# A change to a kernel

A Trainium2 kernel in Tile. Each change is traced through the code before it is run; then its result is given, and at the end why.

## The inputs

From the reference program:

~~~python
kernel_name = 'mk_xattn_ffn_d2_seqx_r8_22d154'
~~~

The reference program's inputs, by name, type and shape:

~~~text
x: float32 [32, 56, 256]
ctx_2048: float32 [32, 1500, 256]
mask_BxS2_bk0: bool [32, 1500]
L0_xattn_decay: float32 []
L0_xattn_W_in: float32 [256, 256]
L0_xattn_b_in: float32 [256]
L0_xattn_W_out: float32 [256, 256]
L0_xattn_b_out: float32 [256]
L0_xattn_gamma: float32 [256]
L0_xattn_beta: float32 [256]
L0_ffn_gate_w: float32 [16, 256]
L0_ffn_w_gate: float32 [16, 176, 256]
L0_ffn_w_up: float32 [16, 176, 256]
L0_ffn_w_down: float32 [16, 256, 176]
L1_ffn_gate_w: float32 [2, 256]
L1_ffn_w_gate: float32 [2, 1024, 256]
L1_ffn_w_up: float32 [2, 1024, 256]
L1_ffn_w_down: float32 [2, 256, 1024]
~~~

## The kernel

This version passes the check below. Parts that the changes do not touch are left out, as marked.

~~~python
from contextlib import ExitStack
import concourse.bass as bass
import concourse.tile as tile
from concourse import mybir
from concourse.masks import make_identity
# ... lines 6 to 11 stand in the diff
AX = mybir.AxisListType
ET = mybir.EngineType
PSUM = bass.MemoryType.PSUM
DRAM = bass.MemoryType.DRAM
P = 128
B, S, D, T = 32, 56, 256, 1500
KD = D // P
NP = B // 2
TOK = 2 * S
NM, JM = 3, 4
NCH = NM * JM
TS = (T - P * JM) // (NM - 1)
TD = P * JM - TS
Q = 32
NE = D // Q
CW = NCH * D
NRING, NXTRA = 5, 4
E0, F0, K0 = 16, 176, 6
E1, F1 = 2, 1024
NQ1 = 4
NU1 = E1 * NQ1
# ... lines 33 to 39 stand in the diff
NB0 = (B * S * K0 + E0 * (P - 1)) // P
NY1 = 3
NB1 = B * S // P + 1
WP = 2 * D + 2
EPS = 1e-5
BIG = 1e30
GONE = -3e38
JW = 3
WIN = P * JW
LATE = T - WIN
SPAN = 2048
FAR = 1 << 17
ISC = 1.0 / 16.0
@with_exitstack
def xattn_ffn_kernel(
    ctx: ExitStack,
    tc: tile.TileContext,
    x: bass.AP,
    cx: bass.AP,
# ... lines 59 to 62 left out
    w_out: bass.AP,
    b_out: bass.AP,
    gamma: bass.AP,
    beta: bass.AP,
    gw0: bass.AP,
    wg0: bass.AP,
    wu0: bass.AP,
    wd0: bass.AP,
    gw1: bass.AP,
    wg1: bass.AP,
    wu1: bass.AP,
    wd1: bass.AP,
    out: bass.AP,
):
    nc = tc.nc
    V, A, PE, G = nc.vector, nc.scalar, nc.tensor, nc.gpsimd
    const = ctx.enter_context(tc.tile_pool(name="const", bufs=1))
    small = ctx.enter_context(tc.tile_pool(name="small", bufs=4))
    at2 = ctx.enter_context(tc.tile_pool(name="at2", bufs=2))
# ... lines 82 to 87 stand in the diff
    cxf = cx.rearrange("b t d -> (b t) d")
    ident = const.tile([P, P], F32, name="ident")
    make_identity(nc, ident)
    ones = const.tile([P, P], F32, name="ones")
    G.memset(ones, 1.0)
    before = const.tile([P, P], F32, name="before")
    G.memset(before, 1.0)
    G.affine_select(
        out=before, in_=before, compare_op=ALU.is_gt, fill=0.0,
        base=0, pattern=[[1, P]], channel_multiplier=-1,
    )
    eps = const.tile([P, 1], F32, name="eps")
    G.memset(eps, EPS)
    valid = const.tile([P, 1], F32, name="valid")
    V.tensor_reduce(
        valid, ident.rearrange("p (h s) -> p h s", s=64)[:, :, 0:S], AX.XY, ALU.add
    )
    row = const.tile([P, 1], F32, name="row")
    V.tensor_reduce(row, before, AX.X, ALU.add)
# ... lines 107 to 112 left out
    V.tensor_scalar(far, valid, -float(FAR), float(FAR - 1), ALU.mult, ALU.add)
    e16 = const.tile([P, E0], F32, name="e16")
    V.tensor_tensor_scan(e16, ones[:, 0:E0], ones[:, 0:E0], -1.0, ALU.mult, ALU.add)
    ids = const.tile([P, NP], F32, name="ids")
    V.tensor_scalar(ids, e16, float(P), row, ALU.mult, ALU.add)
    i128 = const.tile([1, NB1], F32, name="i128")
# ... lines 119 to 121 left out
    V.tensor_scalar(i128, i128, float(P), None, ALU.mult)
    xr = const.tile([P, NP, D], F32, name="xr")
    G.memset(xr, 0.0)
    gw0_sb = const.tile([P, KD, E0], F32, name="gw0_sb")
    gw1_sb = const.tile([P, KD, E1], F32, name="gw1_sb")
    sel = const.tile([P, NP, E0], F32, name="sel")
    pos = const.tile([P, NP, E0], F32, name="pos")
    lvl = const.tile([P, NP, E0], F32, name="lvl")
    idx = const.tile([P, NB0], I32, name="idx")
    ei = const.tile([1, P], I32, name="ei")
# ... lines 132 to 137 stand in the diff
    slots = [ring[:, i, :].rearrange("p (j d) -> p j d", d=D) for i in range(NRING)]
    def load_ctx(b, c):
        nc.sync.dma_start(
            out=c.rearrange("p (m j) d -> p m (j d)", j=JM),
            in_=bass.AP(cx.tensor, b * T * D, [[JM * D, P], [TS * D, NM], [1, JM * D]]),
        )
    def start_of(b):
        return nc.sync.value_load(starts[0:1, b : b + 1], min_val=0, max_val=LATE)
    def window(p, h):
        j = (2 * p + h) % 4 * JW
        return slots[p // 2 if p < 8 else p // 2 + 1][:, j : j + JW, :]
    def load_window(b):
        nc.sync.dma_start(
            out=window(b // 2, b % 2).rearrange("p j d -> p (j d)"),
            in_=cxf[bass.ds(start_of(b) + b * T, WIN), :].rearrange("(p j) d -> p (j d)", j=JW),
        )
    def stats(src):
        st = small.tile([P, 6], F32, tag="st", name="st")
        mv = small.tile([P, 4], F32, tag="mv", name="mv")
        V.bn_stats(out=st, in_=src)
        V.bn_aggr(out=mv[:, 0:2], in_=st)
        return mv
    def inverse_root(dst, var):
        A.activation(dst, var, AF.Ln, bias=eps)
        A.activation(dst, dst, AF.Exp, scale=-0.5)
    def turned_rows(pool, ps, tag, xn):
        tp = ps.tile([P, 512], F32, tag=tag, name="tp")
# ... lines 165 to 182 left out
    def w0_down_pieces():
        half = E0 // 2
        for e in range(half):
            for c in range(2):
                r = 0
                while r < H0:
# ... lines 189 to 192 left out
                    yield lambda r=r, n=n, e=e, o=o, f=f, k=k: nc.sync.dma_start(
# ... lines 194 to 197 left out
    with tc.tile_pool(name="p1", bufs=1) as p1, tc.tile_pool(name="p3", bufs=3) as p3, tc.tile_pool(
        name="xn", bufs=4
    ) as xnp, tc.tile_pool(name="z", bufs=4) as zp, tc.tile_pool(name="p1_ps", bufs=5, space=PSUM) as ps, tc.tile_pool(
        name="p1_acc", bufs=2, space=PSUM
    ) as psa, tc.tile_pool(name="p1_own", bufs=1, space=PSUM) as pso, ExitStack() as p1x:
# ... lines 203 to 249 left out
        cr = ps.tile([P, 512], F32, tag="ps", name="cr")
# ... lines 251 to 258 left out
        cf = ps.tile([P, 512], F32, tag="ps", name="cf")
# ... lines 260 to 291 left out
            wp = ps.tile([P, 512], F32, tag="ps", name="wp")
# ... lines 293 to 299 left out
            wp = ps.tile([P, 512], F32, tag="ps", name="wp")
# ... lines 301 to 308 left out
        cp = ps.tile([P, 512], F32, tag="ps", name="cp")
# ... lines 310 to 313 left out
        vp = ps.tile([P, 512], F32, tag="ps", name="vp")
        for e in range(KD):
            PE.matmul(
                vp[:, 0:D], lhsT=bcol[:, e : e + 1].to_broadcast([P, P]), rhs=wout_sb[:, e, :],
# ... lines 318 to 321 left out
        A.copy(cvec, vp[0:1, 0:D])
# ... lines 323 to 326 left out
        V.tensor_copy(t3[:, 1:2], lower)
        V.memset(t3[:, 2:3], 1.0)
        takes = p1.tile([3, P], F32, name="takes")
        tk = ps.tile([P, 512], F32, tag="ps", name="tk")
        PE.transpose(tk[0:3, 0:P], t3, ident)
# ... lines 332 to 337 stand in the diff
        iota = p1.tile([P, P], F32, name="iota")
        V.tensor_tensor_scan(iota, ones, ones, 0.0, ALU.mult, ALU.add)
        i99 = p2.tile([P, 2, NB0], F32, name="i99")
        V.tensor_scalar(i99[:, 0, :], iota[:, 0:NB0], -float(NOT), None, ALU.add)
        om = p2.tile([P, 4], F32, name="om")
        V.tensor_reduce(
            om[:, 1:2], ident.rearrange("p (g o l) -> p g o l", o=2, l=NLP)[:, :, 1, :], AX.XY,
            ALU.add,
        )
        V.tensor_scalar(om[:, 0:1], om[:, 1:2], -1.0, 1.0, ALU.mult, ALU.add)
        for o in range(2):
            V.tensor_scalar(om[:, 2 + o : 3 + o], om[:, o : o + 1], 0.5, -0.5, ALU.mult, ALU.add)
        for o in (1, 0):
# ... lines 351 to 357 stand in the diff
        V.tensor_scalar(row1, row, 1.0, None, ALU.add)
        base0 = p1.tile([P, E0], F32, name="base0")
        V.memset(base0, 0.0)
        zc = {}
        st = p1.tile([P, NP, 6], F32, name="sts")
        mva = p1.tile([P, NP, 2], F32, name="mva")
        rsa = p1.tile([P, NP], F32, name="rsa")
        def first_stats(o):
            for p in range(o, o + 4):
                V.bn_stats(out=st[:, p, :], in_=xr[:, p, :])
                V.bn_aggr(out=mva[:, p, :], in_=st[:, p, :])
            inverse_root(rsa[:, o : o + 4], mva[:, o : o + 4, 1])
        def first_rows(o):
            for p in range(o, o + 2):
                zc[p] = zp.tile([P, D], F32, tag="z", name="z")
                G.tensor_scalar(
                    zc[p], xr[:, p, :], mva[:, p, 0:1], rsa[:, p : p + 1],
                    ALU.subtract, ALU.mult,
# ... lines 376 to 381 left out
        def sum_in_columns(p):
            sp = ps.tile([P, 512], F32, tag="ps", name="sp")
# ... lines 384 to 394 left out
            sT = ps.tile([P, 512], F32, tag="ps", name="sT")
# ... lines 396 to 402 left out
            bp = ps.tile([P, 512], F32, tag="ps", name="bp")
            PE.matmul(bp[:, 0:D], lhsT=takes, rhs=sm, start=True, stop=True)
            keep(p, bp=bp)
        def first_norm(p):
            V.tensor_tensor(zc[p], zc[p], pend[p]["bp"][:, 0:D], ALU.add)
            mv = stats(zc[p])
            inverse_root(mv[:, 2:3], mv[:, 1:2])
            keep(p, mv=mv)
        def residual(p):
            mv = pend[p]["mv"]
# ... lines 413 to 417 left out
        def second_root(p):
            mv = pend[p]["mv"]
            inverse_root(mv[:, 2:3], mv[:, 1:2])
        def second_norm(p):
            mv = pend[p]["mv"]
            xn = xnp.tile([P, D], F32, tag="xn", name="xn")
# ... lines 424 to 431 left out
        def gate(p):
            lp = ps.tile([P, 512], F32, tag="ps", name="lp")
# ... lines 434 to 454 left out
            rk = ps.tile([P, 512], F32, tag="ps", name="rk")
# ... lines 456 to 462 left out
        def places(p):
# ... lines 464 to 468 left out
            off = small.tile([P, E0], F32, tag="off", name="off")
            V.scalar_tensor_tensor(
                off, lvl[:, p, :], -float(P), pos[:, p, :], ALU.mult, ALU.add
            )
            V.scalar_tensor_tensor(off, off, 1.0, sel[:, p, :], ALU.add, ALU.mult)
            v = vals[:, p % 2]
            V.tensor_tensor(
                v[:, :, 0, :], e16.unsqueeze(1).to_broadcast([P, E0, NLP]),
                lvl[:, p, :].unsqueeze(2).to_broadcast([P, E0, NLP]), ALU.is_equal,
            )
            V.reciprocal(nm[:, 1:2], nm[:, 1:2])
            V.scalar_tensor_tensor(
                v[:, :, 1, :], v[:, :, 0, :], nm[:, 1:2],
                pr.unsqueeze(2).to_broadcast([P, E0, NLP]), ALU.mult, ALU.mult,
            )
            A.activation(v[:, :, 0, :], v[:, :, 0, :], AF.Copy, scale=ids[:, p : p + 1])
# ... lines 485 to 491 stand in the diff
                off[:, 0:n].unsqueeze(2).to_broadcast([P, n, P]), ALU.is_equal,
            )
            for i in range(n, NE):
                G.tensor_scalar(oh[:, i, :], iota, off[:, i : i + 1], None, ALU.is_equal)
            pend[p].setdefault("hots", []).append(oh)
        def busy(n):
            for _ in range(n):
                d = psa.tile([P, 512], F32, tag="acc", name="d")
                PE.matmul(
                    d, lhsT=ident, rhs=slots[B % NRING][:, 0:2, :].rearrange("p j d -> p (j d)"),
                    start=True, stop=True,
                )
        def sorted_in(p, h=None):
            t = pend[p]
            for e in range(E0) if h is None else range(NE * h, NE * h + NE):
                c, g = divmod(e, 4)
                PE.matmul(
                    owned[Q * g : Q * g + Q, c, :],
                    lhsT=vals[:, p % 2, e].rearrange("p o l -> p (o l)"),
# ... lines 511 to 528 left out
        V.tensor_tensor_reduce(
            out=seen, in0=at_t, in1=mrow, scale=1.0, scalar=0.0, op0=ALU.mult, op1=ALU.max,
            accum_out=ends[:, 0:1],
        )
        V.tensor_scalar(at_t, at_t, -1.0, float(SPAN + 1), ALU.mult, ALU.add)
        V.tensor_tensor_reduce(
            out=seen, in0=at_t, in1=mrow, scale=1.0, scalar=0.0, op0=ALU.mult, op1=ALU.max,
            accum_out=ends[:, 1:2],
# ... lines 537 to 630 left out
        bp = ps.tile([P, 512], F32, tag="ps", name="bp")
# ... lines 632 to 653 left out
        bl = ps.tile([P, 512], F32, tag="ps", name="bl")
# ... lines 655 to 660 left out
        ex = p2.tile([P, 1], F32, name="ex")
# ... lines 662 to 668 left out
        ep = ps.tile([P, 512], F32, tag="ps", name="ep")
# ... lines 670 to 674 left out
    def expert_blocks(nb, nq, f, w, ei, wk, ptr, pgu, pht, py, rows_of, done, ahead, wgt=None, side=None):
# ... lines 676 to 680 left out
        xT, at, hs, hT, y = {}, {}, {}, {}, {}
# ... lines 682 to 701 left out
        def turn(i, u):
            tp = pht.tile([P, 512], F32, tag="ht", name="tp")
            a = hs.pop((i, u))
            for c in range(2):
                PE.transpose(tp[0:h, c * P : (c + 1) * P], a[:, c * h : (c + 1) * h], ident)
            hT[i, u] = wk.tile([h, 2 * P], F32, tag="hT", name="hT")
            V.tensor_copy(hT[i, u], tp[0:h, 0 : 2 * P])
        def down(i, u):
# ... lines 710 to 718 left out
            if u == nq - 1:
                done(i, y.pop(i))
        xb = {i: rows_of(i) for i in range(min(ahead, nb))}
        xT[0] = turned_rows(wk, ptr, "tr", xb.pop(0))
        if side:
            side(-1)
        for t in range(len(units) + 2):
            if t < len(units):
                gate_up(*units[t])
            if 0 <= t - 1 < len(units):
                turn(*units[t - 1])
            if t < len(units) and units[t][1] == nq // 2 and units[t][0] + 1 < nb:
                i = units[t][0] + 1
                if i + ahead - 1 < nb:
                    xb[i + ahead - 1] = rows_of(i + ahead - 1)
                xT[i] = turned_rows(wk, ptr, "tr", xb.pop(i))
            if t >= 2:
                down(*units[t - 2])
            if side:
# ... lines 738 to 769 stand in the diff
        yield lambda: V.tensor_scalar(i, v.bitcast(I32), 1, None, ALU.logical_shift_right)
        yield lambda: V.tensor_scalar(i, i, -1.0, float(0x5F3759DF), ALU.mult, ALU.add)
        c = small.tile([P, 1], F32, tag="nw", name="c")
        for _ in range(3):
# ... lines 774 to 823 stand in the diff
    with tc.manual_schedule(
# ... lines 825 to 831 stand in the diff
    ) as pht, tc.tile_pool(name="f0_y", bufs=2, space=PSUM) as py:
        zrow = rt.tile([P, WP], F32, name="zrow")
        G.memset(zrow, 0.0)
        G.memset(zrow[:, WP - 1 : WP], float(FAR))
        def rows_of(i):
            xb = xbp.tile([P, D], F32, tag="xb", name="xb")
            G.indirect_dma_start(
                out=xb, out_offset=None, in_=xn0,
                in_offset=bass.IndirectOffsetOnAxis(ap=idx[:, i : i + 1], axis=0),
            )
            return xb
        def done(i, y):
            yb = wk.tile([P, D], F32, tag="yb", name="yb")
            A.copy(yb, y[:, 0:D])
            nc.sync.dma_start(out=ys0[i * P : (i + 1) * P, :], in_=yb)
        ra = rt.tile([P, NP, E0], F32, name="ra")
        rt1 = rt.tile([P, NP, E0], F32, name="rt1")
        t8s = rt.tile([P, NP, 8], F32, name="t8s")
        def ways(a, b):
            n = b - a
            q = slice(a, b)
            def over(t):
                return t.unsqueeze(1).to_broadcast([P, n, E0])
            for l in range(levels_of(b - 1)):
                yield lambda l=l: V.scalar_tensor_tensor(
                    rt1[:, q] if l else ra[:, q], lvl[:, q], float(l), over(slot[:, l, :]),
                    ALU.is_equal, ALU.mult,
                )
                if l:
                    yield lambda: V.tensor_tensor(ra[:, q], ra[:, q], rt1[:, q], ALU.add)
            yield lambda: V.tensor_tensor(ra[:, q], ra[:, q], lvl[:, q], ALU.subtract)
            yield lambda: V.scalar_tensor_tensor(
                ra[:, q], ra[:, q], float(P), pos[:, q], ALU.mult, ALU.add
            )
            yield lambda: V.scalar_tensor_tensor(
                ra[:, q], ra[:, q], 1.0 - P, sel[:, q], ALU.add, ALU.mult
            )
# ... lines 869 to 880 stand in the diff
            for k in range(KD):
                PE.matmul(
                    gdp[:, k * P : (k + 1) * P], lhsT=gcol[:, k : k + 1].to_broadcast([P, P]),
                    rhs=ident, start=True, stop=True,
                )
# ... lines 886 to 894 stand in the diff
                        next_ = ways_.pop(0)
# ... lines 896 to 941 stand in the diff
    def load_w1():
        for m, w in ((0, wg1), (1, wu1)):
            for k in range(KD):
                nc.sync.dma_start(
                    out=w1_sb[:, :, (2 * k + m) * fq : (2 * k + m + 1) * fq],
                    in_=w[:, k, :].rearrange("p (e f) -> p e f", f=fq),
                )
        nc.sync.dma_start(
            out=w1_sb[:, :, 2 * KD * fq : W1].rearrange("p e (c d) -> p e c d", d=D),
            in_=wd1.rearrange("p (e c) d -> p e c d", c=2),
        )
    so = ctx.enter_context(tc.tile_pool(name="so", bufs=1))
# ... lines 954 to 1019 stand in the diff
            op = po.tile([P, 512], F32, tag="op", name="op")
            for j in range(JW):
                for h in range(2):
                    PE.matmul(
                        op[64 * h : 64 * h + 64, 0:D],
                        lhsT=pT[:, j, 64 * h : 64 * h + 64], rhs=window(p, h)[:, j, :],
                        start=(j == 0), stop=(j == JW - 1),
                    )
            return op
        GP = 4
        dd = so.tile([P, NP], F32, name="dd")
        cum = so.tile([P, GP + 1, E1], F32, name="cum")
        G.memset(cum, 0.0)
        pay = {}
        def sort_rows(p, op, nb):
            pay[p] = payp.tile([P, WP], F32, tag="pay", name="pay")
# ... lines 1036 to 1045 stand in the diff
                gx, pay[p][:, 0:D], 1.0, gd, ALU.mult, ALU.mult, accum_out=dd[:, p : p + 1]
            )
        def sort_four(o):
            d = dd[:, o : o + GP]
            s = small.tile([P, GP, E1], F32, tag="s1", name="s1")
            V.tensor_scalar(s[:, :, 0], d, 0.0, valid, ALU.is_ge, ALU.mult)
            V.tensor_scalar(s[:, :, 1], s[:, :, 0], valid, None, ALU.subtract)
            w = small.tile([P, GP], F32, tag="w1", name="w1")
            V.scalar_tensor_tensor(w, d, -1.0, d, ALU.mult, ALU.min)
            A.activation(w, w, AF.Exp)
            V.tensor_scalar(w, w, 1.0, None, ALU.add)
            V.reciprocal(w, w)
            for i in range(GP):
                V.tensor_tensor(cum[:, i + 1, :], cum[:, i, :], s[:, i, :], ALU.add)
                A.copy(pay[o + i][:, 2 * D : 2 * D + 1], w[:, i : i + 1])
            return s
        def sort_rank(s, ps, tag):
            rk = ps.tile([P, 512], F32, tag=tag, name="rk")
# ... lines 1064 to 1095 left out
        def order_of_blocks():
            n0 = ppt.tile([P, 512], F32, tag="pt", name="n0")
# ... lines 1098 to 1100 left out
            V.scalar_tensor_tensor(
                blk1[:, 0:NY1], blk1[:, 0:NY1], fr[:, 0:1], ones[:, 0:NY1], ALU.is_le, ALU.mult,
                accum_out=fr[:, 1:2],
# ... lines 1104 to 1113 left out
            V.tensor_scalar(idx1, blk1, float(P), row, ALU.mult, ALU.add)
            V.tensor_scalar(
                e1i[:, 0:NY1], e16[0:1, 0:NY1], fr[0:1, 1:2], float(NQ1 * W1), ALU.is_ge, ALU.mult
            )
        def experts_of_rest(ps, tag):
            n0 = ps.tile([P, 512], F32, tag=tag, name="n0")
            PE.matmul(n0[0:1, 0:1], lhsT=ones[:, 0:1], rhs=cum[:, 0, 0:1], start=True, stop=True)
            V.tensor_copy(fr[0:1, 0:1], n0[0:1, 0:1])
            late = blk1[0:1, NY1:NB1]
            V.tensor_scalar(late, late, float(P), fr[0:1, 0:1], ALU.mult, ALU.is_ge)
            V.tensor_scalar(e1i[:, NY1:NB1], late, float(NQ1 * W1), None, ALU.mult)
        def rows_of1(i, pool, tag):
            xb1[i] = pool.tile([P, WP], F32, tag=tag, name="xb1")
            g = G.indirect_dma_start(
                out=xb1[i], out_offset=None, in_=xs1,
                in_offset=bass.IndirectOffsetOnAxis(ap=idx1[:, i : i + 1], axis=0),
            )
            if i < NY1:
# ... lines 1132 to 1198 stand in the diff
        name="f1_ht", bufs=2, space=PSUM
    ) as pht, tc.tile_pool(name="f1_y", bufs=2, space=PSUM) as py:
# ... lines 1201 to 1207 stand in the diff
            if t == 1:
                sort_place(*four[0], sort_rank(four.pop()[1], ptr, "tr"))
            if t == 2:
                experts_of_rest(ptr, "tr")
            i = t // NQ1 + 2
            if t % NQ1 == 1 and i >= NY1 and i < NB1:
                rows_of1(i, wk, "xb1")
        def done1(i, y):
            xb = xb1.pop(i)
            ti = wk.tile([P, 1], I32, tag="ti", name="ti")
            V.tensor_copy(ti, xb[:, WP - 1 : WP])
# ... lines 1219 to 1222 left out
            loose("out", G.indirect_dma_start(
                out=of, out_offset=bass.IndirectOffsetOnAxis(ap=ti[:, 0:1], axis=0),
                in_=ob, in_offset=None, bounds_check=B * S - 1, oob_is_err=False,
            ))
        expert_blocks(
            NB1, NQ1, F1, w1_sb.rearrange("p e w -> p (e w)"), e1i,
            wk, ptr, pgu, pht, py, lambda i: xb1[i][:, 0:D], done1, 1, None, side1,
        )
    with tc.If(nc.values_load(bad[0:1, 0:1], min_val=0, max_val=1)), tc.tile_pool(
        name="g", bufs=2
    ) as gp, tc.tile_pool(name="g1", bufs=1) as g1, tc.tile_pool(
        name="g_tr", bufs=2, space=PSUM
    ) as ptr, tc.tile_pool(name="g_gu", bufs=2, space=PSUM) as pgu, tc.tile_pool(
        name="g_y", bufs=1, space=PSUM
    ) as py:
        def normal(src):
            mv = stats(src)
            inverse_root(mv[:, 2:3], mv[:, 1:2])
            xn = gp.tile([P, D], F32, tag="xn", name="xn")
            V.tensor_scalar(xn, src, mv[:, 0:1], mv[:, 2:3], ALU.subtract, ALU.mult)
            return xn
        for p in range(NP):
            mu = g1.tile([P, T], U8, tag="mu", name="mu")
# ... lines 1246 to 1251 stand in the diff
            V.tensor_scalar(mf, mu, BIG, -BIG, ALU.mult, ALU.add)
            rows = [(c, min(P, T - c * P)) for c in range(NCH)]
            cs = []
            for h in range(2):
                c_ = g1.tile([P, NCH, D], F32, tag=f"c{h}", name="c_")
# ... lines 1257 to 1264 left out
                cs.append(c_)
                for c, n in rows:
                    tp = ptr.tile([P, 512], F32, tag="tr", name="tp")
                    for k in range(KD):
                        PE.transpose(
                            tp[:, k * P : k * P + n], c_[0:n, c, k * P : (k + 1) * P], ident[0:n, 0:n]
# ... lines 1271 to 1274 left out
                    sp = pgu.tile([P, 512], F32, tag="gu", name="sp")
                    half = slice(64 * h, 64 * h + 64)
# ... lines 1277 to 1284 left out
            mx = small.tile([P, 5], F32, tag="mx", name="mx")
            nb = small.tile([P, 3], F32, tag="nb", name="nb")
# ... lines 1287 to 1294 left out
            for c, n in rows:
                tp = ptr.tile([P, 512], F32, tag="tr", name="tp")
                PE.transpose(tp[0:n, 0:P], sc[:, c * P : c * P + n], ident)
                pT = gp.tile([P, P], F32, tag="pT", name="pT")
                A.copy(pT[0:n], tp[0:n, 0:P])
                for h in range(2):
                    half = slice(64 * h, 64 * h + 64)
# ... lines 1302 to 1307 left out
            xn = normal(x2)
# ... lines 1309 to 1321 left out
            for u in range(NU1):
# ... lines 1323 to 1334 left out
                tp = ptr.tile([P, 512], F32, tag="tr", name="tp")
# ... lines 1336 to 1351 left out
def kernel(**inputs):
# ... lines 1353 to 1382 left out
    for name, v in feeds:
        v = np.ascontiguousarray(v)
        arrays[f"in_{name}"] = v
        args.append(
            nc.dram_tensor(
# ... lines 1388 to 1390 left out
    args.append(nc.dram_tensor("out_0", (B, S, D), F32, kind="ExternalOutput").ap())
# ... lines 1392 to 1395 left out
~~~

## The check

Each version is built for the chip and then run in the instruction-level simulator with its race detector on. The run must end, and the outputs must be finite and agree with the reference within bounds. A version can fail by a data race, a semaphore race, a deadlock, NaN or inf, wrong values, a read of memory that it has not written, or a refusal by the build. The simulator fills memory that was never written with NaN and refuses most reads of bytes that still belong to an earlier tile. Tile gives a tile its slot at its first write; tiles of one tag take their slots in the order in which the code first writes them, while other ready work may be reordered; a deadlock over slots is found when the kernel is built. The race detector takes semaphore waits and drains, with what follows from them, as order. Queue order serves between TensorE's matmuls and transposes, except in the row-tile case below; on another engine it does not order a compute instruction's write after an earlier compute instruction's read, whatever the distance. It also counts as data races, when nothing orders them, two engines on one PSUM bank and 32-partition quadrant, reads included; two matmuls from different row tiles of one tiling mode into one bank and quadrant; and two Pool instructions in which different Q7 cores both read or both write the same 16 partitions, the cores being counted from each operand's start partition. A wait on an engine's compute instruction covers its earlier compute instructions. Most reads of SBUF or PSUM bytes last written under another tensor's name are refused, padding included.

## Change 1, to the kernel above

~~~diff
--- before.py
+++ after.py
@@ -6,6 +6,7 @@
 from concourse._compat import with_exitstack
 F32 = mybir.dt.float32
 U8 = mybir.dt.uint8
+BF16 = mybir.dt.bfloat16
 I32 = mybir.dt.int32
 AF = mybir.ActivationFunctionType
 ALU = mybir.AluOpType
@@ -33,7 +34,6 @@
 H0 = F0 // 2
 W0 = 2 * KD * F0 + 2 * D
 W1 = 2 * KD * (F1 // NQ1) + 2 * D
-NE0 = 5
 NL = B * S // P
 NLP = Q // 2
 NOT = 4 * P
@@ -82,6 +82,7 @@
     dram = ctx.enter_context(tc.tile_pool(name="scratch", bufs=1, space=DRAM))
     ctx.enter_context(tc.manual_schedule(engines={ET.PE, ET.DVE, ET.Activation, ET.SP}))
     xn0 = dram.tile([NP * P, D], F32, name="xn0")
+    xr0 = dram.tile([NP * P, D], F32, name="xr0")
     ys0 = dram.tile([NB0 * P, D], F32, name="ys0")
     xs1 = dram.tile([NB1 * P, WP], F32, name="xs1")
     of = out.rearrange("b s d -> (b s) d")
@@ -132,6 +133,12 @@
     wgt = const.tile([P, NB0], F32, name="wgt")
     slot = const.tile([P, NL, E0], F32, name="slot")
     back = const.tile([P, NP, K0], I32, name="back")
+    early = const.tile([P, NP, K0], I32, name="early")
+    terms = const.tile([P, WIN], BF16, name="terms")
+    G.memset(terms, 0.0)
+    pick = const.tile([P, B], BF16, name="pick")
+    V.tensor_copy(pick, ident[:, 0:B])
+    mvq = const.tile([P, NP, 4], F32, name="mvq")
     starts = const.tile([1, B], I32, name="starts")
     bad = const.tile([1, 1], I32, name="bad")
     ring = const.tile([P, NRING, CW], F32, name="ring")
@@ -332,6 +339,7 @@
         V.tensor_copy(takes, tk[0:3, 0:P])
         p0.close()
         p2 = p1x.enter_context(tc.tile_pool(name="p2", bufs=1))
+        ohp = p1x.enter_context(tc.tile_pool(name="oh", bufs=2))
         lev = p2.tile([P, NL, E0], F32, name="lev")
         for l in range(NL):
             G.memset(lev[:, l, :], float(l * P))
@@ -351,7 +359,7 @@
             V.tensor_scalar(
                 i99[:, o, :], i99[:, 0, :], om[:, o : o + 1], om[:, 2 + o : 3 + o], ALU.mult, ALU.add
             )
-        vals = at2.tile([P, NE * P], F32, tag="xn", bufs=1, name="vals")
+        vals = p2.tile([P, NE * P], F32, name="vals")
         vals = vals.rearrange("p (i e o l) -> p i e o l", i=2, e=E0, o=2)
         owned = pso.tile([P, 4, P], F32, name="owned")
         row1 = p2.tile([P, 1], F32, name="row1")
@@ -485,7 +493,7 @@
             keep(p, off=off)
         def ones_at(p, h):
             off = pend[p]["off"][:, NE * h : NE * h + NE]
-            oh = at2.tile([P, NE, P], F32, tag="xq", name="oh")
+            oh = ohp.tile([P, NE, P], F32, tag="oh", name="oh")
             n = NE // 2 if h and p < NP - 1 else NE
             V.tensor_tensor(
                 oh[:, 0:n], iota.unsqueeze(1).to_broadcast([P, n, P]),
@@ -738,32 +746,22 @@
                 side(t)
     def levels_of(p):
         return (TOK * (p + 1) - 1) // P + 1
-    def results(pool, p, n, i):
-        g = pool.tile([P, K0 // 2, D], F32, tag="g", name="g")
-        for k in range(K0 // 2):
-            G.indirect_dma_start(
-                out=g[:, k, :], out_offset=None, in_=ys0[0 : n * P, :],
-                in_offset=bass.IndirectOffsetOnAxis(
-                    ap=back[:, p, 3 * i + k : 3 * i + k + 1], axis=0
-                ),
-            )
+    def blocks_by(p):
+        rows = -(-TOK * (p + 1) * K0 * 7 // (E0 * 6))
+        return E0 * (-(-rows // P))
+    soon = [p for p in range(NP) if blocks_by(p) <= NB0 - E0]
+    NS = len(soon)
+    def result(pool, p, k, n, at):
+        g = pool.tile([P, D], F32, tag="g", name="g")
+        G.indirect_dma_start(
+            out=g, out_offset=None, in_=ys0[0 : n * P, :],
+            in_offset=bass.IndirectOffsetOnAxis(ap=at[:, p, k : k + 1], axis=0),
+        )
         return g
-    def added(p, g):
-        G.tensor_tensor(g[0], g[0], g[1], ALU.add)
-        G.tensor_tensor(g[0][:, 0, :], g[0][:, 0, :], g[0][:, 1, :], ALU.add)
-        G.tensor_tensor(g[0][:, 0, :], g[0][:, 0, :], g[0][:, 2, :], ALU.add)
-        G.tensor_tensor(xr[:, p, :], xr[:, p, :], g[0][:, 0, :], ALU.add)
-    def half_added(p, g, on):
-        for k in (1, 2):
-            on.tensor_tensor(g[:, 0, :], g[:, 0, :], g[:, k, :], ALU.add)
-        on.tensor_tensor(xr[:, p, :], xr[:, p, :], g[:, 0, :], ALU.add)
-    def stats1(src):
-        mv = stats(src)
-        V.tensor_scalar(mv[:, 3:4], mv[:, 0:1], -1.0, None, ALU.mult)
-        return mv
-    def roots(mv):
-        inverse_root(mv[:, 2:3], mv[:, 1:2])
-        A.activation(mv[:, 3:4], mv[:, 3:4], AF.Copy, scale=mv[:, 2:3])
+    def stats_into(mv, src):
+        st = small.tile([P, 6], F32, tag="st", name="st")
+        V.bn_stats(out=st, in_=src)
+        V.bn_aggr(out=mv[:, 0:2], in_=st)
     def roots_by_steps(mv):
         v, y, i = mv[:, 1:2], mv[:, 2:3], mv[:, 2:3].bitcast(I32)
         yield lambda: V.tensor_scalar(v, v, EPS, None, ALU.add)
@@ -774,50 +772,40 @@
             yield lambda: V.tensor_scalar(c, y, y, v, ALU.mult, ALU.mult)
             yield lambda: V.tensor_scalar(c, c, -0.5, 1.5, ALU.mult, ALU.add)
             yield lambda: V.tensor_scalar(y, y, c, None, ALU.mult)
-        yield lambda: V.tensor_scalar(mv[:, 3:4], mv[:, 3:4], y, None, ALU.mult)
+        yield lambda: V.scalar_tensor_tensor(
+            mv[:, 3:4], mv[:, 0:1], -1.0, y, ALU.mult, ALU.mult
+        )
+    def roots_of(a, b):
+        inverse_root(mvq[:, a:b, 2], mvq[:, a:b, 1])
+        V.scalar_tensor_tensor(
+            mvq[:, a:b, 3], mvq[:, a:b, 0], -1.0, mvq[:, a:b, 2], ALU.mult, ALU.mult
+        )
     def normed(dst, src, mv):
         A.activation(dst, src, AF.Identity, bias=mv[:, 3:4], scale=mv[:, 2:3])
-    def query_rows(p, mv):
-        xn = at2.tile([P, NE * P], F32, tag="xn", bufs=1, name="xn")
-        normed(
-            xn.rearrange("p (e a q) -> p e a q", a=4, q=Q),
-            xr[:, p, :].rearrange("p (e q) -> p e q", q=Q).unsqueeze(2).to_broadcast([P, NE, 4, Q]),
-            mv,
-        )
+    def query_rows(p, pool):
+        xn = pool.tile([P, D], F32, tag="xq_n", bufs=2, name="xn")
+        normed(xn, xr[:, p, :], mvq[:, p])
         return xn
-    def queries(pool, ps, tag, xn, half, xq=None):
-        if xq is None:
-            xq = pool.tile([P, NE, P], F32, tag="xq", name="xq")
+    def queries(p, pool, ps, tag, xn):
         tp = ps.tile([P, 512], F32, tag=tag, name="tp")
-        for i in range(NE // 2):
-            e = NE // 2 * half + i
+        for k in range(KD):
+            PE.transpose(tp[:, k * P : (k + 1) * P], xn[:, k * P : (k + 1) * P], ident)
+        xqs[p] = pool.tile([P, KD, P], F32, tag="xq", bufs=2, name="xq")
+        A.activation(
+            xqs[p].rearrange("p k c -> p (k c)"), tp[:, 0:D], AF.Copy, scale=ISC
+        )
+    def turn(p, i, ps, tag, on):
+        h, k = divmod(i, KD)
+        tp = ps.tile([P, 512], F32, tag=tag, name="tp")
+        for j in range(JW):
             PE.transpose(
-                tp[:, i * P : (i + 1) * P],
-                xn[:, e * P : e * P + P], ident,
-            )
-        A.copy(xq[:, NE // 2 * half : NE // 2 * (half + 1), :].rearrange("p e c -> p (e c)"), tp)
-        return xq
-    mvq, xqs = {}, {}
-    mus, cTs = {}, {}
-    def mask_terms(p):
-        mus[p] = at2.tile([P, WIN], U8, tag="mu", bufs=3, name="mu")
-        for h in range(2):
-            nc.sync.dma_start(
-                out=mus[p][64 * h : 64 * h + 64, :],
-                in_=mask[2 * p + h, bass.ds(start_of(2 * p + h), WIN)].partition_broadcast(64),
-            )
-    def turn(p, pool=None):
-        if pool:
-            cT = pool.tile([P, 2 * JW, NE, Q], F32, tag="cT", bufs=2, name="cT")
-        else:
-            n = 2 * JW * p
-            cT = slots[4][:, n : n + 2 * JW, :].rearrange("p j (e q) -> p j e q", q=Q)
-        j = 2 * JW * (p % 2)
-        V.transpose(
-            out=cT.rearrange("p j e q -> p j (e q)"),
-            in_=slots[p // 2 if p < 8 else p // 2 + 1][:, j : j + 2 * JW, :],
-        )
-        cTs[p] = cT
+                tp[:, j * P : (j + 1) * P], window(p, h)[:, j, k * P : (k + 1) * P], ident
+            )
+        on(cTs[p][:, h, k, :], tp[:, 0:WIN])
+    xqs, cTs = {}, {}
+    cpool = slots[4].rearrange("p j d -> p (j d)").rearrange(
+        "p (i h k t) -> p i h k t", i=2, h=2, k=KD
+    )
     gd = at2.tile([P, D], F32, bufs=1, name="gd")
     toks = at2.tile([P, NP], F32, bufs=1, name="toks")
     far1 = at2.tile([P, 1], F32, bufs=1, name="far1")
@@ -825,7 +813,7 @@
         engines={ET.PE, ET.DVE, ET.Activation, ET.SP, ET.Pool}
     ), tc.tile_pool(name="f0", bufs=3) as wk, tc.tile_pool(name="f0r", bufs=1) as rt, tc.tile_pool(
         name="f0x", bufs=5
-    ) as xbp, tc.tile_pool(name="res0", bufs=2) as resp, tc.tile_pool(
+    ) as xbp, tc.tile_pool(name="res0", bufs=6) as resp, tc.tile_pool(
         name="f0_tr", bufs=2, space=PSUM
     ) as ptr, tc.tile_pool(name="f0_gu", bufs=2, space=PSUM) as pgu, tc.tile_pool(
         name="f0_ht", bufs=2, space=PSUM
@@ -869,12 +857,19 @@
             for p in range(a, b):
                 yield lambda p=p: V.max(out=t8s[:, p, :], in_=ra[:, p, :])
             yield lambda: V.tensor_scalar(
-                back[:, q], t8s[:, q, 0:K0], -1.0, 0.0, ALU.add, ALU.max
-            )
-        gs = {}
-        ways_ = [f for a, b in ((0, NE0), (NE0, NP)) for f in ways(a, b)]
-        mvs, steps = {}, {}
+                t8s[:, q, 0:K0], t8s[:, q, 0:K0], -1.0, 0.0, ALU.add, ALU.max
+            )
+            yield lambda: V.tensor_copy(back[:, q], t8s[:, q, 0:K0])
+            for n_ in sorted({blocks_by(p) for p in soon if a <= p < b}):
+                ps_ = [p for p in soon if a <= p < b and blocks_by(p) == n_]
+                yield lambda g=slice(ps_[0], ps_[-1] + 1), n_=n_: V.tensor_scalar(
+                    early[:, g], t8s[:, g, 0:K0], float(n_ * P - 1), None, ALU.min
+                )
+        ways_ = [f for a, b in ((0, 4), (4, NP)) for f in ways(a, b)]
+        steps = {}
+        xns = {}
         gcol = rt.tile([P, KD], F32, name="gcol")
+        wrow = rt.tile([B, WIN], U8, name="wrow")
         def for_second_sort():
             V.tensor_tensor(gcol, gw1_sb[:, :, 0], gw1_sb[:, :, 1], ALU.subtract)
             gdp = ptr.tile([P, 512], F32, tag="tr", name="gdp")
@@ -886,9 +881,32 @@
             V.tensor_copy(gd, gdp[:, 0:D])
             V.tensor_scalar(toks, e16, float(TOK), tok, ALU.mult, ALU.add)
             V.tensor_scalar(far1, far, 1.0, None, ALU.add)
+        def late_or_bad():
+            V.tensor_tensor(
+                t8s[:, 0:NS, 0:K0], t8s[:, 0:NS, 0:K0], early[:, 0:NS], ALU.subtract
+            )
+            V.tensor_reduce(gcol[:, 0:1], t8s[:, 0:NS, 0:K0], AX.XY, ALU.max)
+            lp = ptr.tile([P, 512], F32, tag="tr", name="lp")
+            PE.transpose(lp[0:1, 0:P], gcol[:, 0:1], ident)
+            V.tensor_reduce(t8s[0:1, 0, 0:1], lp[0:1, 0:P], AX.X, ALU.max)
+            V.tensor_scalar(bad, t8s[0:1, 0, 0:1], 0.0, bad, ALU.is_gt, ALU.max)
+        todo = [(blocks_by(p) + 4, p, k) for p in soon for k in range(K0)]
+        sums = []
+        def summed(t, n):
+            for _ in range(n):
+                if sums and sums[0][0] <= t:
+                    _, p, k, g = sums.pop(0)
+                    V.tensor_tensor(xr[:, p, :], xr[:, p, :], g, ALU.add)
+                    if k == K0 - 1:
+                        stats_into(mvq[:, p], xr[:, p, :])
+                        if p < 2:
+                            steps[p] = list(roots_by_steps(mvq[:, p]))
+                            xns[t + 8] = p
         def side(t):
             if t == NB0 - 4:
                 for_second_sort()
+            if t == NB0 - 5:
+                late_or_bad()
             if t > 1:
                 for _ in range(3):
                     if ways_:
@@ -896,46 +914,47 @@
                         next_()
             if 0 < t <= B // 2:
                 load_window(t - 1)
-            if t in (18, 19):
-                turn(t - 18)
-            if NB0 - 3 <= t < NB0:
-                mask_terms(t - NB0 + 3)
+            if t == B // 2 + 1:
+                nc.sync.dma_start(
+                    out=xr0.rearrange("(p r) d -> r p d", r=P), in_=xr,
+                )
+            if 0 < t - B // 2 - 1 <= B:
+                b = t - B // 2 - 2
+                nc.sync.dma_start(
+                    out=wrow[b : b + 1, :], in_=mask[b : b + 1, bass.ds(start_of(b), WIN)]
+                )
+            if t == 56:
+                G.tensor_scalar(terms[0:B], wrow, BIG, -BIG, ALU.mult, ALU.add)
+            if 60 <= t < 68:
+                p, i = divmod(t - 60, 4)
+                if i == 0:
+                    cTs[p] = cpool[:, p]
+                turn(p, i, ptr, "tr", V.tensor_copy if i % 2 else A.copy)
             if t % 3 == 0 and 0 < t - 3 * NRING <= NB1:
                 j = t - 3 * NRING
                 nc.sync.dma_start(
                     out=xs1.rearrange("(p j) d -> p j d", j=NB1)[:, j - 3 : j, :],
                     in_=zrow.unsqueeze(1).to_broadcast([P, 3, WP]),
                 )
-            for p in range(NE0):
-                t0 = E0 * levels_of(p) + 4
-                if t in (t0, t0 + 2):
-                    gs.setdefault(p, []).append(
-                        results(resp, p, E0 * levels_of(p), (t - t0) // 2)
-                    )
-                if t == t0 + 8:
-                    added(p, gs.pop(p))
-                if p >= 3:
-                    continue
-                if t == t0 + 14:
-                    mvq[p] = stats1(xr[:, p, :])
-                if p >= 2:
-                    continue
-                if t == t0 + 15:
-                    steps[p] = list(roots_by_steps(mvq[p]))
+            summed(t, 2)
+            for _ in range(1 if t < NB0 - 5 else 2):
+                if todo and todo[0][0] <= t:
+                    _, p, k = todo.pop(0)
+                    sums.append((t + 4, p, k, result(resp, p, k, blocks_by(p), early)))
+            for p in list(steps):
                 for _ in range(4):
-                    if steps.get(p):
+                    if steps[p]:
                         steps[p].pop(0)()
-                if t == t0 + 20:
-                    mvs[p] = query_rows(p, mvq[p])
-                if t == t0 + 21:
-                    xqs[p] = queries(at2, ptr, "tr", mvs[p], 0)
-                if t == t0 + 22:
-                    queries(at2, ptr, "tr", mvs[p], 1, xqs[p])
+            if t in xns:
+                p = xns[t]
+                xns[t] = query_rows(p, rt)
+                queries(p, at2, ptr, "tr", xns[t])
         expert_blocks(
             NB0, 1, F0, w0_sb.rearrange("p e w -> p (e w)"), ei,
             wk, ptr, pgu, pht, py, rows_of, done, 4, wgt, side,
         )
-        assert not ways_
+        assert not ways_ and not todo
+        summed(NB0 + 9, len(sums))
     w0p.close()
     w1_sb = ring[:, 0:4, :].rearrange("p s (u w) -> p (s u) w", w=W1)
     fq = F1 // NQ1
@@ -954,66 +973,54 @@
     payp = ctx.enter_context(tc.tile_pool(name="pay", bufs=7))
     with tc.manual_schedule(
         engines={ET.PE, ET.DVE, ET.Activation, ET.SP, ET.Pool}
-    ), tc.tile_pool(name="at", bufs=1) as at, tc.tile_pool(name="res1", bufs=2) as resp, tc.tile_pool(
+    ), tc.tile_pool(name="at", bufs=2) as at, tc.tile_pool(name="ex", bufs=1) as ex, tc.tile_pool(
+        name="res1", bufs=6
+    ) as resp, tc.tile_pool(name="at_x", bufs=4, space=PSUM) as px, tc.tile_pool(
         name="at_sc", bufs=1, space=PSUM
-    ) as psc, tc.tile_pool(name="at_pt", bufs=3, space=PSUM) as ppt, tc.tile_pool(
+    ) as psc, tc.tile_pool(name="at_pt", bufs=2, space=PSUM) as ppt, tc.tile_pool(
         name="at_o", bufs=1, space=PSUM
     ) as po:
         for i in range(NXTRA):
-            c = at.tile([P, NCH, D], F32, name=f"extra{i}")
-            slots.append(c)
-        nbig = at.tile([P, 1], F32, name="nbig")
-        G.memset(nbig, -BIG)
+            slots.append(ex.tile([P, NCH, D], F32, name=f"extra{i}"))
+        A.preload_act_table_set("natural_log_exp_and_others")
         gap = so.tile([1, 1], F32, name="gap")
-        A.preload_act_table_set("natural_log_exp_and_others")
         for b in range(B // 2, B):
             load_window(b)
-        def mask_added(p):
-            mf = at.tile([P, JW, P], F32, tag="mf", bufs=2, name="mf")
-            A.activation(
-                mf, mus.pop(p).rearrange("c (p j) -> c j p", j=JW), AF.Identity, scale=BIG, bias=nbig
-            )
-            return mf
-        def scores(cT, xq):
-            sps = psc.tile([P, 4, 512], F32, tag="sp", name="sp")
-            for e in range(NE):
-                for h in range(2):
-                    for a in range(4):
-                        PE.matmul(
-                            sps[64 * h : 64 * h + 64, a, 0 : Q * JW],
-                            lhsT=xq[Q * a : Q * a + Q, e, 64 * h : 64 * h + 64],
-                            rhs=cT[Q * a : Q * a + Q, JW * h : JW * h + JW, e, :],
-                            start=(e == 0), stop=(e == NE - 1),
-                        )
+        def scores(p):
+            sps = psc.tile([P, 512], F32, tag="sp", name="sp")
+            cT, xq = cTs.pop(p), xqs.pop(p)
+            halves = [(h, slice(64 * h, 64 * h + 64)) for h in range(2)]
+            for h, r in halves:
+                b = 2 * p + h
+                PE.matmul(
+                    sps[r, 0:WIN], lhsT=pick[:, b : b + 1].to_broadcast([P, 64]),
+                    rhs=terms.rearrange("b (q j) -> b j q", j=JW), start=True, stop=False,
+                )
+            for k in range(KD):
+                for h, r in halves:
+                    PE.matmul(
+                        sps[r, 0:WIN], lhsT=xq[:, k, r], rhs=cT[:, h, k, :],
+                        start=False, stop=(k == KD - 1),
+                    )
             return sps
-        def masked(sps, mf):
-            sc = at.tile([P, JW, P], F32, tag="sc", bufs=2, name="sc")
-            mx = small.tile([P, 5], F32, tag="mx", name="mx")
-            for j in range(JW):
-                V.tensor_tensor_reduce(
-                    out=sc[:, j, :].rearrange("p (a q) -> p a q", q=Q),
-                    in0=sps[:, :, Q * j : Q * j + Q],
-                    in1=mf[:, j, :].rearrange("p (a q) -> p a q", q=Q), scale=1.0,
-                    scalar=-3.0e38, op0=ALU.add, op1=ALU.max, accum_out=mx[:, j : j + 1],
-                )
-            V.tensor_reduce(mx[:, 4:5], mx[:, 0:JW], AX.X, ALU.max)
-            return sc, mx
-        def softmax(sc, mx):
-            nb = small.tile([P, 3], F32, tag="nb", name="nb")
-            V.tensor_scalar(nb[:, 0:1], mx[:, 4:5], -ISC, None, ALU.mult)
-            sf = sc.rearrange("p j q -> p (j q)")
-            A.activation(sf, sf, AF.Exp, bias=nb[:, 0:1], scale=ISC, accum_out=nb[:, 1:2])
+        def highest(sps):
+            nb = small.tile([P, 4], F32, tag="nb", name="nb")
+            V.tensor_reduce(nb[:, 0:1], sps[:, 0:WIN], AX.X, ALU.max, negate=True)
             return nb
-        def inverse(mx, nb):
+        def softmax(sps, nb):
+            sc = at.tile([P, WIN], F32, tag="sc", name="sc")
+            A.activation(sc, sps[:, 0:WIN], AF.Exp, bias=nb[:, 0:1], accum_out=nb[:, 1:2])
+            return sc
+        def inverse(nb):
             V.reciprocal(nb[:, 1:2], nb[:, 1:2])
             V.scalar_tensor_tensor(
-                nb[:, 2:3], mx[:, 4:5], -0.5 * BIG, nb[:, 1:2], ALU.is_gt, ALU.mult
+                nb[:, 2:3], nb[:, 0:1], 0.5 * BIG, nb[:, 1:2], ALU.is_lt, ALU.mult
             )
         def turned(sc):
-            pT = at.tile([P, JW, P], F32, tag="pT", bufs=2, name="pT")
+            pT = at.tile([P, JW, P], F32, tag="pT", name="pT")
             tp = ppt.tile([P, 512], F32, tag="pt", name="tp")
             for j in range(JW):
-                PE.transpose(tp[:, j * P : (j + 1) * P], sc[:, j, :], ident)
+                PE.transpose(tp[:, j * P : (j + 1) * P], sc[:, j * P : (j + 1) * P], ident)
             A.copy(pT.rearrange("p j c -> p (j c)"), tp[:, 0:WIN])
             return pT
         def attend(p, pT):
@@ -1036,10 +1043,15 @@
             V.scalar_tensor_tensor(
                 pay[p][:, D : 2 * D], op[:, 0:D], nb[:, 2:3], xr[:, p, :], ALU.mult, ALU.add
             )
-            return stats1(pay[p][:, D : 2 * D])
+            G.tensor_copy(pay[p][:, WP - 1 : WP], toks[:, p : p + 1])
+            return stats(pay[p][:, D : 2 * D])
+        def sort_root(mv):
+            inverse_root(mv[:, 2:3], mv[:, 1:2])
         def sort_norm(p, mv):
-            normed(pay[p][:, 0:D], pay[p][:, D : 2 * D], mv)
-            A.copy(pay[p][:, WP - 1 : WP], toks[:, p : p + 1])
+            V.tensor_scalar(
+                pay[p][:, 0:D], pay[p][:, D : 2 * D], mv[:, 0:1], mv[:, 2:3],
+                ALU.subtract, ALU.mult,
+            )
         def sort_gate(p):
             gx = so.tile([P, D], F32, tag="gx", name="gx")
             V.scalar_tensor_tensor(
@@ -1132,67 +1144,69 @@
                 tc.add_to_no_dep_group("xs1", g.ins)
         def apart():
             G.memset(gap, 0.0)
-        def results_until(p):
-            while sent[0] < due[min(p, NP - 1)]:
-                results(*queue[sent[0]])
-                sent[0] += 1
-        mfs = {0: mask_added(0)}
-        mvs, four, late = {}, [], []
+        def into_sums(p, k, g):
+            G.tensor_tensor(xr[:, p, :], xr[:, p, :], g, ALU.add)
+        roots_of(2, NS)
+        todo = [(p, k) for p in range(NS, NP) for k in range(K0)]
+        due = [len(todo) * (r + 1) // (NP - 7) for r in range(NP - 7)]
+        late = len(todo)
+        sums = []
+        xns = {p: query_rows(p, at) for p in (2,)}
+        mvs, four = {}, []
         held = None
         for p in range(NP + 1):
             if p == NP - 1:
                 order_of_blocks()
-            if p + 2 < NP:
-                roots(mvq[p + 2])
+            if p == NP - 6:
+                roots_of(NS, NP)
             if p - 2 in mvs:
-                roots(mvs[p - 2])
-            if p + 2 < NP:
-                xn = query_rows(p + 2, mvq.pop(p + 2))
-            if p + 3 < NP:
-                mask_terms(p + 3)
+                sort_root(mvs[p - 2])
+            if p < NP:
+                sps = scores(p)
+            if held:
+                op = attend(held[0], held[1])
             if p - 2 in mvs:
                 sort_norm(p - 2, mvs.pop(p - 2))
+                sort_gate(p - 2)
             if p < NP:
-                sps = scores(cTs.pop(p), xqs.pop(p))
-                sc, mx = masked(sps, mfs.pop(p))
-                nb = softmax(sc, mx)
-                if p + 2 < NP:
-                    turn(p + 2, at)
-                inverse(mx, nb)
+                nb = highest(sps)
+                sc = softmax(sps, nb)
             if held:
-                op = attend(held[0], held[1])
                 mvs[held[0]] = sort_rows(held[0], op, held[2])
                 if held[0] == 7:
                     load_w1()
                 held = None
-            for i in range(2):
-                if p + NE0 < NP:
-                    fresh = results(resp, p + NE0, NB0, i)
-                if late:
-                    half_added(*late.pop())
-                if p + NE0 < NP:
-                    late.append((p + NE0, fresh, V if i else G))
-            if p + 3 < NP:
-                mvq[p + 3] = stats1(xr[:, p + 3, :])
             if p + 2 < NP:
-                xqs[p + 2] = queries(at2, ppt, "pt", xn, 0)
-                queries(at2, ppt, "pt", xn, 1, xqs[p + 2])
+                queries(p + 2, at, px, "x", xns.pop(p + 2))
+                cTs[p + 2] = at.tile([P, 2, KD, WIN], F32, tag="cT", name="cT")
+                for i in range(2 * KD):
+                    turn(p + 2, i, px, "x", V.tensor_copy if i % 2 == 0 else A.copy)
+                    if i == 0:
+                        inverse(nb)
+            elif p < NP:
+                inverse(nb)
             if four:
                 sort_place(*four[0], sort_rank(four.pop()[1], ppt, "pt"))
-            if 0 <= p - 2 < NP:
-                sort_gate(p - 2)
-                if (p - 2) % GP == GP - 1:
-                    o = p - 2 - GP + 1
-                    four.append((o, sort_four(o)))
+            if 0 <= p - 2 and (p - 2) % GP == GP - 1:
+                o = p - 2 - GP + 1
+                four.append((o, sort_four(o)))
             if p < NP:
                 held = (p, turned(sc), nb)
-            if p + 1 < NP:
-                mfs[p + 1] = mask_added(p + 1)
+            if p + 3 < NP:
+                xns[p + 3] = query_rows(p + 3, at)
+            for s in sums:
+                into_sums(*s)
+                if s[1] == K0 - 1:
+                    stats_into(mvq[:, s[0]], xr[:, s[0], :])
+            sums = []
+            while todo and p < len(due) and len(todo) > late - due[p]:
+                a, k = todo.pop(0)
+                sums.append((a, k, result(resp, a, k, NB0, back)))
             if p == NP - 1:
                 for i in range(NY1):
                     apart()
                     rows_of1(i, payp, "pay")
-        assert not four
+        assert not four and not todo and not sums
     with tc.tile_pool(name="f1", bufs=3) as wk, tc.tile_pool(
         name="f1_tr", bufs=2, space=PSUM
     ) as ptr, tc.tile_pool(name="f1_gu", bufs=2, space=PSUM) as pgu, tc.tile_pool(
@@ -1201,7 +1215,7 @@
         last = NP - GP
         def side1(t):
             if t == -1:
-                roots(mvs[NP - 1])
+                sort_root(mvs[NP - 1])
                 sort_norm(NP - 1, mvs.pop(NP - 1))
                 sort_gate(NP - 1)
                 four.append((last, sort_four(last)))
@@ -1246,6 +1260,10 @@
             nc.sync.dma_start(
                 out=mu, in_=bass.AP(mask.tensor, 2 * p * T, [[T, 2], [0, 64], [1, T]])
             )
+            nc.sync.dma_start(out=xr[:, p, :], in_=xr0[p * P : (p + 1) * P, :])
+            for k in range(K0):
+                g_ = result(gp, p, k, NB0, back)
+                V.tensor_tensor(xr[:, p, :], xr[:, p, :], g_, ALU.add)
             xT = turned_rows(gp, ptr, "tr", normal(xr[:, p, :]))
             sc = g1.tile([P, T], F32, tag="sc", name="sc")
             mf = g1.tile([P, T], F32, tag="mf", name="mf")
~~~

### Trace

Step 1. Hunks in diff order.
- `BF16` is added and `NE0` goes.
- `xr0` is a new DRAM tile. New const tiles are `early`, `terms`, `pick` and `mvq`.
- Pool `oh` (bufs 2) replaces the at2 tag "xq" for `oh`; `vals` moves from at2 to p2.
- `results`, `added`, `half_added`, `stats1`, `roots` and `mask_terms` go. `blocks_by`, `soon`, `result`, `stats_into`, `roots_of` and new `queries`/`turn` arrive.
- f0: `res0` has 6 slots, `ways` also writes `early`, and `late_or_bad`, `todo`, `sums`, `wrow` and the `xr0` store are new.
- Attention: pools at, ex, res1, at_x(4), at_sc(1), at_pt(2), at_o(1); the mask goes in by a bf16 matmul; the loop is reordered.
- side1 calls `sort_root`. The fallback reloads `xr` from `xr0` and adds all six results.

Step 2. Constants. NB0 = (10752 + 2032)//128 = 99. `blocks_by(p)` takes 49(p+1) rows: 16 for p 0-1, 32 for 2-4, 48 for 5-6, 64 for 7-9, 80 for 10-12, 96 for 13. The bound is 83, so `soon` is 0..12 and NS = 13.

Step 3. Is `early` written before its first gather? `ways(0,4)` yields 7+3+4+1+1+2 = 18 closures and `ways(4,16)` yields 27+3+12+1+1+4 = 48. At three per turn from t=2, the first 18 end at t=7 and all 66 at t=23. The groups of the second part (p4; 5-6; 7-9; 10-12) are contiguous, so `slice(ps_[0], ps_[-1] + 1)` is exact. The first gather is at t=20 for p=0, and p=2 starts at t=36. Every row has its writer.

Step 4. Are the gathered `ys0` blocks stored? At turn t, `down(*units[t - 2])` has issued the store of block t-2. At t=20 blocks through 18 exist and 0..15 are needed; at t=86, the first gather of pair 10, blocks through 84 exist and 0..79 are needed. `ALU.min` with n*128-1 keeps the index inside `ys0[0 : n * P, :]`.

Step 5. Does `todo` empty? There are 78 items: t=20-31, 36-53, 54-65, 68-85, then p10-12 take 8 items at t=86-93 and 10 at t=94-98. The last turn is 100, so `assert not ways_ and not todo` holds.

Step 6. Can six "g" slots hold them? Each is freed by the V add four turns later. In the single-rate part `summed` precedes the issue, so four are live. At t=94 five are live, and at t=95 six. At t=96 the add for t=92 leaves five, two are issued, and the seventh waits for the add of t=97. At t=97 and 98 eight are wanted, and Pool waits for adds at t=98 and 99. V needs nothing that the printed code queues on Pool behind these: the last `rows_of` is block 98, issued at t=94. The body of `gate_up` is left out; a Pool step inside it that V consumes in the same turn would close a cycle at t=97. No printed line does so. This stays a residual risk.

Step 7. `late_or_bad` at t=94 subtracts `early` from `t8s` in place; `back` was copied by t=23. Column 0 of `gcol` is reused, then rewritten by `for_second_sort` at t=95. The `lp` transpose is [128,1] to [1,128]. The update of `bad` uses an int32 [1,1] pointer scalar with an fp32 immediate; the Trainium skill's VectorE page says a [P,1] operand is read at its own dtype and converted. It is legal by that rule.

Step 8. `xr0` is stored at t=17, and the first add to `xr` is at t=24, so it holds the pre-FFN rows. The fallback reads `xr0[p*P:(p+1)*P]`, matching "(p r) d -> r p d", and adds six rows from `back`. An early clamp therefore costs only the fallback.

Step 9. Statistics. The last item of p=0 is issued at t=25 and added at t=29; 13 root steps at four per turn end at t=32, and `xns[37]` uses them. For p=1 the turns are 35, 38 and 43. For p10-12 the closing `summed(NB0 + 9, len(sums))` finishes every item before `roots_of(2, NS)`. The argument is evaluated before popping, so none is left.

Step 10. Mask. `wrow` rows arrive at t=18..49, all 32, and `terms[0:B]` is written at t=56. Rows 32..127 are zero by `G.memset(terms, 0.0)`, so K=128 reads no NaN. An unmasked entry gives BIG-BIG = 0, a masked one -1e30, finite in bf16. `pick[:, b]` selects row b. "b (q j) -> b j q" puts key 3q+j at column 128j+q, the same place as transposed `window[:, j]`, whose partition q holds key 3q+j.

Step 11. Accumulation. Does the second `start=True` wipe the first half? The Trainium skill's PSUM page puts the clearing at bank times written quadrants: h=0 is quadrants 0-1, h=1 is 2-3. Each half's fp32 matmuls then accumulate on set bits. Both use the whole 128-row height, so no row tiles mix. bf16 operands are paired with bf16, fp32 with fp32.

Step 12. Softmax. `negate=True` gives -max, and the queries already carry ISC. A fully masked row has 1e30, so `is_lt` 0.5e30 gives 0; otherwise 1/sum.

Step 13. `cpool`: 2·2·2·384 = 3072 is exactly slot 4; windows use slots 0-3 and 5-8, so there is no overlap. Turns run at t=60..67, after all windows of p 0-1. `load_w1` rewrites ring slots 0-3 after `attend(7)`, while later turns read extras.

Step 14. Loop. p=0: scores(0), queries and cT for 2, `xns[3]`, two gathers of pair 13. p=1 adds them. p=8: `due[8]` = 18, the last two are issued; p=9 adds and takes stats; p=10 runs `roots_of(13, 16)` and then `query_rows(13)`. p=16: attend(15) leaves `mvs[15]` for side1. Tags xq, xq_n and cT each have at most two live tiles: `scores(p)` precedes the writes of xq and cT for p+2, and `queries(p + 2, ...)` reads its xq_n tile before `query_rows(p + 3, at)` writes the next.

Step 15. PSUM banks: f0 has 2+2+2+2 = 8; attention 4+1+2+1 = 8. Five "x" tiles a turn over four slots wait only for an earlier evacuation. "pay": at p=15, pairs 12-14 plus three gathered blocks make six, and pair 15 makes seven of seven.

Step 16. Space. Attention's at2 drops xn, 4 KiB xq pairs and mu; `at` is about 22 KiB against about 18 KiB, a net fall. In phase 1 the moves add about 2.4 KiB (1.4 KiB const, vals 4, oh 8, minus at2's shrinkage). The total cannot be formed from the printed lines.

Step 17. Weighing. No printed line gives a fault. The riskiest new access is the gather into the seventh "g" tile at t=96, closed by the add in `summed(t, 2)` at t=97, which depends on no later Pool work in view. The second risk is the phase 1 space. The forecast is that the version passes.

Verdict before the run: it passes the check (chance of passing: 77 in 100).

### Result

The version passed the check. It also gave the right result on a Trainium2 chip.

## Why change 1 passed

A near version read memory that it had not written, or went out of bounds:

~~~text
RuntimeError: Attempt to read data for sbuf tensor mvq_119 (id: 32) accessed memory that's uninitialized
~~~

From that version to this one:

~~~diff
--- before.py
+++ after.py
@@ -1149,7 +1149,8 @@
         roots_of(2, NS)
         todo = [(p, k) for p in range(NS, NP) for k in range(K0)]
-        due = [2 * len(todo) * (r + 1) // (2 * (NP - 6)) for r in range(NP - 6)]
+        due = [len(todo) * (r + 1) // (NP - 7) for r in range(NP - 7)]
+        late = len(todo)
         sums = []
-        xns = {p: query_rows(p, at) for p in (2, 3)}
+        xns = {p: query_rows(p, at) for p in (2,)}
         mvs, four = {}, []
         held = None
@@ -1157,5 +1158,5 @@
             if p == NP - 1:
                 order_of_blocks()
-            if p == NP - 5:
+            if p == NP - 6:
                 roots_of(NS, NP)
             if p - 2 in mvs:
@@ -1192,6 +1193,6 @@
             if p < NP:
                 held = (p, turned(sc), nb)
-            if p + 4 < NP:
-                xns[p + 4] = query_rows(p + 4, at)
+            if p + 3 < NP:
+                xns[p + 3] = query_rows(p + 3, at)
             for s in sums:
                 into_sums(*s)
@@ -1199,5 +1200,5 @@
                     stats_into(mvq[:, s[0]], xr[:, s[0], :])
             sums = []
-            while todo and p < len(due) and len(todo) > 18 - due[p]:
+            while todo and p < len(due) and len(todo) > late - due[p]:
                 a, k = todo.pop(0)
                 sums.append((a, k, result(resp, a, k, NB0, back)))
~~~

The narrowest place is `mvq` for the late pairs 13 to 15. `query_rows` reads columns 2 and 3 through `normed`, and only `roots_of(NS, NP)` writes those columns for them. That call reads columns 0 and 1, written by `stats_into`.

Here `due` is 2(r+1) for nine turns. The last two gathers are issued at p=8, and their adds and pair 15's statistics follow at the end of p=9. `if p == NP - 6:` calls `roots_of` at the start of p=10. `xns[p + 3] = query_rows(p + 3, at)` first reads pair 13 at the end of p=10.

The near version used `xns[p + 4]`, so `query_rows(13)` came at the end of p=9, while its `if p == NP - 5:` put the roots at p=11. The message names `mvq_119` as uninitialized. It does not name the instruction; likely it is this `activation` with `bias=mv[:, 3:4]` and `scale=mv[:, 2:3]`. Its gathers ran to p=9, with pair 15's statistics at the end of p=10. Moving the roots earlier alone would therefore have made `roots_of` read unwritten statistics (not run).

The rule that memory must be written before it is read comes from the check and the message; the order comes from the code.

The trace in hindsight. Step 14 decided it: last gathers at p=8, statistics at p=9, then "p=10 runs `roots_of(13, 16)` and then `query_rows(13)`". That is exactly the order the near version broke, though step 17 ranked the "g" slots as riskier.

Step 16 is false in "about 18 KiB": the old `at` tags mf, sc and pT took 3 KiB each and cT 12 KiB, 21 KiB without the extras. The net fall still holds: at2 shrinks by about 11 KiB.

Step 6 rested on the left-out body of `gate_up`, and step 16 left the phase 1 total open. The build and the run settle both: no slot cycle, and the space suffices.

To carry over. When a pipeline's prefetch distance or the turn of a batched computation is changed, compute for the first pair of the batch the turn of its first read, and for the last pair the turn of its last input. The batched write must fall between the two.
